# A change to a kernel

A Trainium2 kernel in Tile for eight cores. Each change is traced through the code before it is run; then its result is given, and at the end why.

## The kernel

This version passes the check below. Parts that the changes do not touch are left out, as marked.

~~~python
import numpy as np
import concourse.bass as bass
import concourse.tile as tile
from concourse import mybir
from concourse.kernels.custom_comms.mesh import tile_mesh_allgather_device
BF = mybir.dt.bfloat16
F32 = mybir.dt.float32
AF = mybir.ActivationFunctionType
OP = mybir.AluOpType
AX = mybir.AxisListType
GROUPS = [list(range(8))]
NT = 19
NC = 146
L = 16
WARM = 24
# ... lines 16 to 21 stand in the diff
def kernel(tc, ins, outs):
    nc = tc.nc
    out = outs[0]
    V, S, G, PE, SY = nc.vector, nc.scalar, nc.gpsimd, nc.tensor, nc.sync
    from contextlib import ExitStack
    es = ExitStack()
    cst = es.enter_context(tc.sbuf_pool(name="cst", bufs=1))
    gw = es.enter_context(tc.sbuf_pool(name="gw", bufs=2))
    prc_x = ExitStack()
    prc = prc_x.enter_context(tc.sbuf_pool(name="prc", bufs=1))
# ... lines 32 to 38 stand in the diff
    def T(shape, dt=BF, name=None):
        pool = late[0] if name in TML else prp if name in TMP else prc if name in TMC or name.startswith("x3_") else cst
        return pool.tile(shape, dt, name=name)
    import ml_dtypes
    ident_np = np.eye(128, dtype=np.float32)
    ident_d = nc.inline_tensor(ident_np.astype(ml_dtypes.bfloat16), name="k_ident")
    mask_np = np.zeros((2, 128, 2), dtype=np.float32)
    mask_np[1, :, 0] = 1.0
    mask_np[0, :, 1] = 1.0
    mask_d = nc.inline_tensor(mask_np, name="k_mask")
    ident = T([128, 128], name="ident")
    bas_b = T([128, 2, 3], name="bas_b")
    wsp = T([128, 2, 768], name="wsp")
    wba = T([128, 2, 256], name="wba")
    S.dma_start(out=bas_b[:], in_=ins["L0_tok_bases"].rearrange("(t p) k -> p t k", p=128))
    S.dma_start(out=ident[:], in_=ident_d[:, :])
    S.dma_start(out=wsp[:], in_=ins["L0_tok_W_spline"].rearrange("(t p) k -> p t k", p=128))
    S.dma_start(out=wba[:], in_=ins["L0_tok_W_base"].rearrange("(t p) k -> p t k", p=128))
    pid = SY.partition_id()
    half = pid % 2
    x = ins["x"][0].rearrange("c h w -> c (h w)").rearrange("(t p) n -> p t n", p=128)
    xr = T([128, 2, 2080], name="xr")
# ... lines 61 to 70 stand in the diff
    G.dma_start(out=gpre[:], in_=ins["L0_attn_g_pre"].rearrange("(t p) -> p t", p=128))
    htx = T([128, 2, 256], name="htx")
    txt = ins["txt"][0]
    SY.dma_start(out=htx[:], in_=txt[bass.ds(half * 256, 256), :].rearrange("(u p) e -> p u e", p=128))
    hx = T([64, 256], name="hx")
    SY.dma_start(out=hx[32:64, :], in_=txt[224:256, :])
    memk = T([128, 4], name="memk")
    SY.dma_start(out=memk[:], in_=ins["L0_attn_mem_kv"][0].rearrange("h d n -> (h d) n"))
    memv = T([128, 4], name="memv")
    SY.dma_start(out=memv[:], in_=ins["L0_attn_mem_kv"][1].rearrange("h d n -> (h d) n"))
    mask = T([128, 2], F32, name="mask")
    SY.dma_start(out=mask[:], in_=mask_d[bass.ds(half, 1), :, :].rearrange("o p k -> (o p) k"))
    wout = T([128, 256], name="wout")
    SY.dma_start(out=wout[:], in_=ins["L0_attn_w_out"][:, :])
    gout = T([128, 256], name="gout")
    SY.dma_start(out=gout[:], in_=ins["L0_attn_g_out"][:].partition_broadcast(128))
    bout = T([128, 256], name="bout")
    SY.dma_start(out=bout[:], in_=ins["L0_attn_b_out"][:].partition_broadcast(128))
    wih_n = T([128, 8, 256], name="wih_n")
    SY.dma_start(out=wih_n[:], in_=ins["L0_ffn_W_ih"].rearrange("(t p) k -> p t k", p=128))
    whh_n = T([128, 8, 256], name="whh_n")
    SY.dma_start(out=whh_n[:], in_=ins["L0_ffn_W_hh"].rearrange("(t p) k -> p t k", p=128))
    bihh = T([128, 2, 8], name="bihh")
    SY.dma_start(out=bihh[:, 0, :], in_=ins["L0_ffn_b_ih"].rearrange("(t p) -> p t", p=128))
    SY.dma_start(out=bihh[:, 1, :], in_=ins["L0_ffn_b_hh"].rearrange("(t p) -> p t", p=128))
    wl = T([128, 2, 2], name="wl")
    for l in range(2):
        SY.dma_start(out=wl[:, l, :], in_=ins["L0_ffn_W_lin"][l].rearrange("(t p) -> p t", p=128))
    bl = T([128, 2], name="bl")
    SY.dma_start(out=bl[:], in_=ins["L0_ffn_b_lin"][:].partition_broadcast(128))
# ... lines 101 to 116 stand in the diff
        return ps.tile(shape, dt, name=tag, tag=tag, bufs=bufs)
    def keep_warm(n):
# ... lines 119 to 127 stand in the diff
            k, ct = kk // 2, kk % 2
            for et in range(2):
                if k < 3:
                    src = wsp[:, et, ct * 384:(ct + 1) * 384].rearrange("p (c k) -> p k c", k=3)[:, k, :]
                else:
# ... lines 133 to 149 stand in the diff
    xnT = T([128, 2, NT * 128], name="xnT")
    kmx = T([128, 10], F32, name="kmx")
# ... lines 152 to 435 stand in the diff
            for u in range(2):
                for ct in range(2):
                    (S.copy if ct else V.tensor_copy)(out=x3T[:, :, ct, 132 + 8 * u:140 + 8 * u],
                                                      in_=pt[:, u, ct, :].rearrange("p (c s) -> p s c", s=16))
        else:
            for ct in range(2):
# ... lines 442 to 480 stand in the diff
        S.activation(X[g][:, 0].rearrange("p t c -> p (t c)"), gp[g][:, 0:2 * w], AF.Tanh)
        sgt = gw.tile([128, 3, 2, w], BF, name=f"sgt{g}")
        ng = 2 if k < XONLY - 1 else 3
        S.activation(sgt[:, 0:ng].rearrange("p j t c -> p (j t c)"), gp[g][:, 2 * w:(2 + 2 * ng) * w], AF.Sigmoid)
        return sgt
    def product(k, g, sgt):
        a, b = GCOL[g]
        tt_ = gw.tile([128, 2, 2, b - a], BF, name=f"tt{g}")
        V.tensor_tensor(tt_[:], sgt[:, 0:2], X[g][:], OP.mult)
        return tt_
    def state(k, g, tt_):
        a, b = GCOL[g]
        X[g] = new_x(g)
        V.tensor_tensor(X[g][:, 1], tt_[:, 0], tt_[:, 1], OP.add)
    def hidden(k, g, sgt):
        d, s = steps[k]
        a, b = GCOL[g]
        th = gw.tile([128, 2, b - a], BF, name=f"th{g}")
        S.activation(th[:], X[g][:, 1], AF.Tanh)
        if k >= WARM:
            hn = Hs[:, s, :, a:b]
        elif k == WARM - 1:
            hn = h0s[:, :, a:b]
        else:
            hn = gw.tile([128, 2, b - a], BF, name=f"h{g}")[:]
        V.tensor_tensor(hn, sgt[:, 2], th[:], OP.mult)
        if k == WARM - 1:
            if g == 0:
                V.tensor_scalar(h0s[:, :, 0:1], h0s[:, :, 0:1], mask[:, 0:1], None, OP.mult)
                V.tensor_scalar(X[g][:, 1, :, 0:1], X[g][:, 1, :, 0:1], mask[:, 0:1], None, OP.mult)
            G.tensor_copy(out=c0s[:, :, a:b], in_=X[g][:, 1])
        if k == WARM + 15:
            G.tensor_copy(out=c1s[:, :, a:b], in_=X[g][:, 1])
        hprev[g] = hn
    def cell(k, g):
        sgt = gates(k, g)
        tt_ = product(k, g, sgt)
        state(k, g, tt_)
        if k >= XONLY - 1:
            hidden(k, g, sgt)
    late_h = [None]
    def slot(k, g):
        xpart(k, g)
        hpart(k, g)
        sgt = gates(k, g)
        tt_ = product(k, g, sgt)
        if late_h[0] is not None:
            hidden(*late_h[0])
        state(k, g, tt_)
        late_h[0] = (k, g, sgt)
    def flush():
        hidden(*late_h[0])
        late_h[0] = None
    def account(s):
        dl = lp.tile([128, NC], F32, name="ct", bufs=2)
        for ct in range(2):
            PE.matmul(dl[:], wlr[:, ct, :], Hs[:, s, ct, :], start=ct == 0, stop=ct == 1)
        w = gw.tile([128, 2, NC], BF, name="w")
        V.scalar_tensor_tensor(w[:], dl[:].unsqueeze(1).to_broadcast([128, 2, NC]), thr[:, 0:1], Hs[:, s], OP.is_gt, OP.mult)
        G.tensor_tensor(Ss[:, s + 1], Ss[:, s], w[:], OP.add)
    def partial(t, a, extra=None):
        ob = lp.tile([128, 256], F32, name="co", bufs=3)
        for ct in range(2):
            dst = ob[:, ct * 128:(ct + 1) * 128]
            for i in range(3):
                PE.matmul(dst, a[ct][i], dg[:, i, ct, :], start=ct == 0 and i == 0, stop=False, skip_group_check=True)
            if extra is not None:
                PE.matmul(dst, extra[ct], ident[:], start=False, stop=False, skip_group_check=True)
        V.tensor_tensor(op[:, t, :], ob[:], h2[:, t, :], OP.add)
# ... lines 550 to 575 stand in the diff
    evo = evp.tile([128, 8, 18 * 256], BF, name="evo")
    Hs = T([128, 16, 2, NC], name="Hs")
    Ss = T([128, 17, 2, NC], name="Ss")
    G.memset(Ss[:, 0], 0.0)
    c1s = T([128, 2, NC], name="c1s")
    op = T([128, 18, 256], name="op")
    ev2 = T([128, 8, 260], F32, name="ev2")
    pay2 = T([128, 260], F32, name="pay2")
    cc_x = ExitStack()
    cc = cc_x.enter_context(tc.collective(replica_groups=GROUPS, shared_outs=[evo[:], ev2[:]], sems=6))
    incs = {}
    def send(q, dst, src):
        incs[q] = (cc.remote_dma_broadcast_einops(dst, src, remote_sem=cc.sems[q], repeat="R p f -> S p R f"), dst)
    def send_tiles(q, a, b):
        send(q, evo[:, :, a * 256:b * 256], op[:, a:b, :].rearrange("p t e -> p (t e)"))
    with tc.manual_schedule(engines=MAN):
        for k in range(WARM, K):
            s = steps[k][1]
            for g in range(NG):
                slot(k, g)
# ... lines 596 to 608 left out
    for ct in range(2):
# ... lines 610 to 612 left out
    V.tensor_copy(out=pay2[:, 256:258], in_=ce[:, :, 0, 128])
    V.tensor_copy(out=pay2[:, 258:260], in_=ce[:, :, 1, 16])
# ... lines 615 to 619 left out
    for ct in range(2):
        V.tensor_scalar(kx[:, ct], ce[:, ct, 1, 0:16].unsqueeze(2).to_broadcast([128, 16, 16]), fmb[:, ct:ct + 1], None, OP.mult)
        for i, src in enumerate((Hs[:, :, ct, 130:146], Ss[:, 0:16, ct, 130:146], Ss[:, 1:17, ct, 130:146])):
# ... lines 623 to 636 left out
    V.tensor_copy(out=car[:, :, 1, 0, :], in_=tt[:, :, 0, 0, :])
# ... lines 638 to 651 left out
        V.tensor_copy(out=kb[:, r, 1], in_=ksr[:, r, 1, :].unsqueeze(2).to_broadcast([128, 2, 128]))
# ... lines 653 to 655 left out
        S.copy(out=kT[:, r, :], in_=kp2[:])
# ... lines 657 to 663 left out
        S.dma_start(out=out[b, 4096 + hf * 256:4096 + (hf + 1) * 256, :].rearrange("(u p) e -> p u e", p=128), in_=tv)
    es.close()
~~~

## The check

Each version is built for the chip and then run in the instruction-level simulator with its race detector on. The run must end, and the outputs must be finite and agree with the reference within bounds. A version can fail by a data race, a semaphore race, a deadlock, NaN or inf, wrong values, a read of memory that it has not written, or a refusal by the build. The simulator fills memory that was never written with NaN and refuses most reads of bytes that still belong to an earlier tile. Tile gives a tile its slot at its first write; tiles of one tag take their slots in the order in which the code first writes them, while other ready work may be reordered; a deadlock over slots is found when the kernel is built.

## Change 1, to the kernel above

~~~diff
--- before.py
+++ after.py
@@ -16,6 +16,13 @@
 XONLY = 8
 GATE = (4, 5, 0, 1, 2, 3, 6, 7)
 GCOL = ((0, 49), (49, 98), (98, 146))
+QT0 = 45.0
+BT0 = 48.5
+CT0 = 67.5
+CTS = (0, 2.2, 3.6, 7.0, 10.6, 14.2, 17.8, 22.5, 27.5, 32.5)
+XTS = (9.8, 11.3, 13.3, 14.8, 16.9, 18.4, 20.5, 22.0)
+HT0 = 24.2
+SLOT = 0.87
 def input_shard_spec():
     b = ("core_a", "core_b")
     return {"x": (b, None, None, None), "txt": (b, None, None)}
@@ -32,7 +39,7 @@
     pre = ExitStack()
     prp = pre.enter_context(tc.sbuf_pool(name="prp", bufs=1))
     TMP = {"xr", "wsp", "wba", "wqkv_n", "htx", "hx", "wih_n", "whh_n", "wt", "sg", "sgb", "xnT", "vv", "ek", "sgh",
-           "wih_p", "gout", "gout16", "bd", "wr", "ma", "bout", "wout", "hb"}
+           "wih_p", "gout", "gout16", "bd", "tba", "tb2", "wr", "ma", "bout", "wout", "hb"}
     TMC = {"hy", "qT", "mcat", "n2", "mv2"}
     TML = {"Hs", "Ss", "op", "ev2", "pay2", "ce", "oneb", "kx", "htt", "car", "tot", "kb", "kT", "c1s"}
     late = []
@@ -61,10 +68,9 @@
     SY.dma_start(out=xr[:, 0, 32:2080], in_=x[:, 0, bass.ds(half * 2048, 2048)])
     SY.dma_start(out=xr[:, :, 0:32], in_=x[:, :, bass.ds((1 - half) * 2048 + 2016, 32)])
     SY.dma_start(out=xr[:, 1, 32:2080], in_=x[:, 1, bass.ds(half * 2048, 2048)])
-    tbias = T([128, 256], name="tbias")
-    G.memset(tbias[:], 0.0)
-    G.dma_start(out=tbias[0:1, :], in_=ins["L0_tok_b_spline"][None, :])
-    G.dma_start(out=tbias[1:2, :], in_=ins["L0_tok_b_base"][None, :])
+    tba = T([128, 2, 256], name="tba")
+    G.dma_start(out=tba[:, 0, :], in_=ins["L0_tok_b_spline"][:].partition_broadcast(128))
+    G.dma_start(out=tba[:, 1, :], in_=ins["L0_tok_b_base"][:].partition_broadcast(128))
     wqkv_n = T([128, 2, 384], name="wqkv_n")
     G.dma_start(out=wqkv_n[:], in_=ins["L0_attn_w_qkv"].rearrange("(t p) k -> p t k", p=128))
     gpre = T([128, 2], name="gpre")
@@ -101,16 +107,23 @@
     att = T([128, 2, 2], name="att")
     SY.dma_start(out=att[:, 0, :], in_=ins["L0_ffn_fw_att"][0].rearrange("(t p) -> p t", p=128))
     SY.dma_start(out=att[:, 1, :], in_=ins["L0_ffn_bw_att"][0].rearrange("(t p) -> p t", p=128))
-    bas = T([128, 2, 3], F32, name="bas")
-    V.tensor_copy(out=bas[:], in_=bas_b[:])
+    plan = []
+    def at(t, fn, *a):
+        plan.append((t, len(plan), fn, a))
     ones = T([128, 128], name="ones")
     V.memset(ones[:], 1.0)
     zero = T([128, 512], name="zero")
-    G.memset(zero[:], 0.0)
+    V.memset(zero[:], 0.0)
     onec = T([128, 1], name="onec")
     V.memset(onec[:], 1.0)
     nhalf = T([128, 8], F32, name="nhalf")
-    G.memset(nhalf[:], -0.5)
+    V.memset(nhalf[:], -0.5)
+    mv = T([128, NT + 1, 2], F32, name="mv")
+    bd = T([128, 3, 128], name="bd")
+    V.memset(bd[:], 0.0)
+    tb2 = T([128, 256], F32, name="tb2")
+    at(17.6, lambda: V.tensor_tensor(tb2[:], tba[:, 0, :], tba[:, 1, :], OP.add))
+    bas = T([128, 2, 3], F32, name="bas")
     psx = ExitStack()
     ps = psx.enter_context(tc.psum_pool(name="ps", bufs=1))
     def P(tag, shape, bufs, dt=F32):
@@ -119,9 +132,10 @@
         wz = P("cx", [128, 512], 1)
         for i in range(n):
             PE.matmul(wz[:], zero[:, 0:128], zero[:], start=True, stop=True, skip_group_check=True)
-    keep_warm(16)
+    at(10.0, keep_warm, 18)
+    at(13.0, lambda: V.tensor_copy(out=bas[:], in_=bas_b[:]))
     wt = T([128, 8, 256], name="wt")
-    for q in range(4):
+    def prep_wt(q):
         pt = P("pt", [128, 2, 256], 2, BF)
         for i in range(2):
             kk = q * 2 + i
@@ -133,17 +147,19 @@
                     src = wba[:, et, ct * 128:(ct + 1) * 128]
                 PE.transpose(pt[:, i, et * 128:(et + 1) * 128], src, ident[:])
         V.tensor_copy(out=wt[:, q * 2:(q + 1) * 2, :], in_=pt[:])
+    for q in range(4):
+        at(16.0 + 0.5 * q, prep_wt, q)
     wr = T([128, 2, 384], name="wr")
     gpre32 = T([128, 2], F32, name="gpre32")
-    V.tensor_copy(out=gpre32[:], in_=gpre[:])
-    for ct in range(2):
-        V.tensor_scalar(wr[:, ct, 0:128], wqkv_n[:, ct, 0:128], gpre32[:, ct:ct + 1], None, OP.mult)
-        V.tensor_scalar(wr[:, ct, 128:256], wqkv_n[:, ct, 256:384], gpre32[:, ct:ct + 1], None, OP.mult)
-        V.tensor_scalar(wr[:, ct, 256:384], wqkv_n[:, ct, 128:256], gpre32[:, ct:ct + 1], None, OP.mult)
+    def prep_wr():
+        V.tensor_copy(out=gpre32[:], in_=gpre[:])
+        for ct in range(2):
+            V.tensor_scalar(wr[:, ct, 0:128], wqkv_n[:, ct, 0:128], gpre32[:, ct:ct + 1], None, OP.mult)
+            V.tensor_scalar(wr[:, ct, 128:256], wqkv_n[:, ct, 256:384], gpre32[:, ct:ct + 1], None, OP.mult)
+            V.tensor_scalar(wr[:, ct, 256:384], wqkv_n[:, ct, 128:256], gpre32[:, ct:ct + 1], None, OP.mult)
+    at(19.0, prep_wr)
     sg = T([128, 8, 16, 130], name="sg")
     xv = xr[:].rearrange("p t (c s) -> p t s c", s=16)
-    mv = T([128, NT + 1, 2], F32, name="mv")
-    V.memset(mv[:], 1.0)
     hsc = T([128, 2, NT + 1], F32, name="hsc")
     hb = T([128, NT, 256], name="hb")
     hy = T([128, NT, 256], name="hy")
@@ -152,284 +168,389 @@
     qT = T([128, NT * 128], name="qT")
     vv = T([128, NT, 128], name="vv")
     wk = pre.enter_context(tc.sbuf_pool(name="wk", bufs=4))
+    hrc = {t: hb[:, t, :] for t in range(16)}
+    hrc.update({16: htx[:, 0, :], 17: htx[:, 1, :], 18: hx[:, :]})
     def rows(t):
         return 64 if t == 18 else 128
-    last_pow = [None]
-    def ln_pair(tiles, hsrc):
-        n = len(tiles)
-        t0 = tiles[0]
-        r = rows(t0)
-        for i, t in enumerate(tiles):
-            st = wk.tile([128, 6], F32, name="st", bufs=8)
-            V.bn_stats(out=st[:r, :], in_=hsrc[i])
-            V.bn_aggr(out=mv[:r, t, :], in_=st[:r, :])
+    def bases(a, b):
+        for ct in range(2):
+            sgb = wk.tile([128, 2, 130], BF, name="sgb")
+            S.activation(sgb[:], xv[:, ct, a:b, :], AF.Sigmoid)
+            G.tensor_tensor(sg[:, 6 + ct, a:b, :], sgb[:], xv[:, ct, a:b, :], OP.mult)
+            for k in range(3):
+                S.activation(sg[:, k * 2 + ct, a:b, :], xv[:, ct, a:b, :], AF.Sigmoid, scale=bas[:, ct, k:k + 1])
+    st = {}
+    def tok_tile(dst, lhs):
+        for kk in range(8):
+            PE.matmul(dst, lhs(kk), wt[:, kk, :], start=kk == 0, stop=kk == 7)
+    def tok(p):
+        hp = P("hp", [128, 2, 256], 2)
+        for i in range(2):
+            tok_tile(hp[:, i, :], lambda kk: sg[:, kk, 2 * p + i, 2:130])
+        st["hp", p] = hp
+    def tok_out(p):
+        V.tensor_tensor(hb[:, 2 * p:2 * p + 2, :], st.pop(("hp", p))[:], tb2[:].unsqueeze(1).to_broadcast([128, 2, 256]), OP.add)
+    sgh = T([128, 8, 32], name="sgh")
+    def halo_gather():
+        G.tensor_copy(out=sgh[:].rearrange("p k (j s) -> p k s j", j=2), in_=sg[:, :, :, 0:2])
+    def halo_tok():
+        hp = P("hp", [128, 2, 256], 2)
+        tok_tile(hp[0:32, 0, :], lambda kk: sgh[:, kk, :])
+        st["hp", "h"] = hp
+    def halo_out():
+        V.tensor_tensor(hx[0:32, :], st.pop(("hp", "h"))[0:32, 0, :], tb2[0:32, :], OP.add)
+    def ln_stats(tiles):
+        n, t0, r = len(tiles), tiles[0], rows(tiles[0])
+        for t in tiles:
+            s6 = wk.tile([128, 6], F32, name="st", bufs=8)
+            V.bn_stats(out=s6[:r, :], in_=hrc[t])
+            V.bn_aggr(out=mv[:r, t, :], in_=s6[:r, :])
         tmp = wk.tile([128, 2, 2], F32, name="tmp")
         V.tensor_scalar(tmp[:r, 0, 0:n], mv[:r, t0:t0 + n, 1], 1e-5, None, OP.add)
         V.tensor_scalar(tmp[:r, 1, 0:n], mv[:r, t0:t0 + n, 1], 1e-30, None, OP.max)
+        st["tmp", t0] = tmp
+    def ln_pow(tiles):
+        n, t0, r = len(tiles), tiles[0], rows(tiles[0])
         pw = wk.tile([128, 2, 2], F32, name="pw")
-        last_pow[0] = G.tensor_tensor(pw[:r, :, 0:n], tmp[:r, :, 0:n], nhalf[:r, 0:4].rearrange("p (a b) -> p a b", b=2)[:, :, 0:n], OP.pow)
+        G.tensor_tensor(pw[:r, :, 0:n], st.pop(("tmp", t0))[:r, :, 0:n],
+                        nhalf[:r, 0:4].rearrange("p (a b) -> p a b", b=2)[:, :, 0:n], OP.pow)
+        st["pw", t0] = pw
+    def ln_apply(tiles):
+        n, t0, r = len(tiles), tiles[0], rows(tiles[0])
+        pw = st.pop(("pw", t0))
         s2 = wk.tile([128, 2], F32, name="s2")
         V.scalar_tensor_tensor(s2[:r, 0:n], pw[:r, 0, 0:n], 1.6e13, pw[:r, 1, 0:n], OP.mult, OP.min)
+        xs = []
         V.tensor_scalar(hsc[:r, 0, t0:t0 + n], pw[:r, 0, 0:n], 1.0, None, OP.add)
         V.scalar_tensor_tensor(hsc[:r, 1, t0:t0 + n], mv[:r, t0:t0 + n, 0], -1.0, pw[:r, 0, 0:n], OP.mult, OP.mult)
-        pt = P("pt", [128, 2, 2, 128], 2, BF)
         for i, t in enumerate(tiles):
             xn = wk.tile([128, 256], BF, name="xn", bufs=4)
-            V.tensor_scalar(xn[:r, :], hsrc[i], mv[:r, t, 0:1], s2[:r, i:i + 1], OP.subtract, OP.mult)
+            V.tensor_scalar(xn[:r, :], hrc[t], mv[:r, t, 0:1], s2[:r, i:i + 1], OP.subtract, OP.mult)
+            xs.append(xn)
+        st["xn", t0] = xs
+    def ln_tr(tiles):
+        t0, r = tiles[0], rows(tiles[0])
+        pt = P("pt", [128, 2, 2, 128], 2, BF)
+        for i, xn in enumerate(st.pop(("xn", t0))):
             for ct in range(2):
                 PE.transpose(pt[:, ct, i, 0:r], xn[:r, ct * 128:(ct + 1) * 128], ident[:r, :r])
-        w = r * n
-        S.copy(out=xnT[:, :, t0 * 128:t0 * 128 + w], in_=pt[:].rearrange("p t i c -> p t (i c)")[:, :, 0:w])
-    def kmax_pair(g, t0):
+        st["pt", t0] = pt
+    def ln_out(tiles, on_act):
+        t0, r = tiles[0], rows(tiles[0])
+        w = r * len(tiles)
+        (S.copy if on_act else V.tensor_copy)(out=xnT[:, :, t0 * 128:t0 * 128 + w],
+                                              in_=st.pop(("pt", t0))[:].rearrange("p t i c -> p t (i c)")[:, :, 0:w])
+    def kmax_mm(p):
         kp = P("kp", [128, 256], 1)
         for ct in range(2):
-            PE.matmul(kp[:], wr[:, ct, 256:384], xnT[:, ct, t0 * 128:t0 * 128 + 256], start=ct == 0, stop=ct == 1)
-        V.tensor_reduce(out=kmx[:, g:g + 1], in_=kp[:], axis=AX.X, op=OP.max)
-    qn_ = [0]
-    def q_pair(tiles):
-        qn_[0] += 1
-        t0 = tiles[0]
-        n = len(tiles)
-        r = rows(t0)
-        qv = P(("qq", "qv")[qn_[0] % 2], [128, 2, 128], 1)
-        for i, t in enumerate(tiles):
+            PE.matmul(kp[:], wr[:, ct, 256:384], xnT[:, ct, p * 256:p * 256 + 256], start=ct == 0, stop=ct == 1)
+        st["kp", p] = kp
+    def kmax(p):
+        V.tensor_reduce(out=kmx[:, p:p + 1], in_=st.pop(("kp", p))[:], axis=AX.X, op=OP.max)
+    def hy_tile(t):
+        r = rows(t)
+        S.activation(hy[:r, t, :], hrc[t], AF.Identity, bias=hsc[:r, 1, t:t + 1], scale=hsc[:r, 0, t:t + 1])
+    def ln_at(t, tiles, on_act, p=None):
+        at(t, ln_stats, tiles)
+        at(t + 1.1, ln_pow, tiles)
+        at(t + 2.2, ln_apply, tiles)
+        at(t + 3.1, ln_tr, tiles)
+        at(t + 3.7, ln_out, tiles, on_act)
+        if p is not None:
+            at(t + 4.3, kmax_mm, p)
+            at(t + 4.8, kmax, p)
+    for p in range(8):
+        at(15.0 + 2.85 * p, bases, 2 * p, 2 * p + 2)
+        b0 = 19.4 + 2.9 * p
+        at(b0, tok, p)
+        at(b0 + 2.7, tok_out, p)
+        ln_at(b0 + 3.3, [2 * p, 2 * p + 1], p >= 6, p)
+    ln_at(17.0, [16, 17], False, 8)
+    at(42.0, halo_gather)
+    at(44.0, halo_tok)
+    at(44.8, halo_out)
+    ln_at(45.4, [18], True)
+    for i, t in enumerate((16, 17, 8, 9, 0, 1, 2, 3, 4, 5, 6, 7, 10, 11, 12, 13, 18, 14, 15)):
+        at(40.0 + 0.95 * i, hy_tile, t)
+    def q_mm(i, tiles):
+        r = rows(tiles[0])
+        qv = P(("qq", "qv")[i % 2], [128, 2, 256], 1)
+        for j, t in enumerate(tiles):
             for ct in range(2):
-                PE.matmul(qv[:r, i, :], xnT[:, ct, t * 128:t * 128 + r], wr[:, ct, 0:128], start=ct == 0, stop=ct == 1)
+                PE.matmul(qv[:r, j, 0:128], xnT[:, ct, t * 128:t * 128 + r], wr[:, ct, 0:128], start=ct == 0, stop=ct == 1)
+        st["q", i] = qv
+    def q_max(i, tiles):
+        n, r = len(tiles), rows(tiles[0])
         qm = wk.tile([128, 8], F32, name="qm")
-        qsrc = qv[:r, 0:n, :].rearrange("p i (h d) -> p i h d", d=32)
+        qsrc = st["q", i][:r, 0:n, 0:128].rearrange("p i (h d) -> p i h d", d=32)
         V.tensor_reduce(out=qm[:r, 0:4 * n].rearrange("p (i h) -> p i h", h=4), in_=qsrc, axis=AX.X, op=OP.max)
         qs = wk.tile([128, 2, 4, 32], BF, name="qs")
         V.tensor_tensor(qs[:r, 0:n], qsrc,
                         qm[:r, 0:4 * n].rearrange("p (i h) -> p i h", h=4).unsqueeze(3).to_broadcast([r, n, 4, 32]), OP.subtract)
+        st["q", i] = qs
+    def q_exp(i, tiles):
+        n, r = len(tiles), rows(tiles[0])
         eq = wk.tile([128, 2, 4, 32], BF, name="eq")
-        S.activation(eq[:r, 0:n], qs[:r, 0:n], AF.Exp)
+        S.activation(eq[:r, 0:n], st["q", i][:r, 0:n], AF.Exp)
+        st["q", i] = eq
+    def q_sum(i, tiles):
+        n, r = len(tiles), rows(tiles[0])
         qsum = wk.tile([128, 8], F32, name="qsum")
-        V.tensor_reduce(out=qsum[:r, 0:4 * n], in_=eq[:r, 0:n].rearrange("p i h d -> p (i h) d"), axis=AX.X, op=OP.add)
+        V.tensor_reduce(out=qsum[:r, 0:4 * n], in_=st["q", i][:r, 0:n].rearrange("p i h d -> p (i h) d"), axis=AX.X, op=OP.add)
         qrec = wk.tile([128, 8], F32, name="qrec")
         V.reciprocal(qrec[:r, 0:4 * n], qsum[:r, 0:4 * n])
+        st["qr", i] = qrec
+    def q_norm(i, tiles):
+        n, r = len(tiles), rows(tiles[0])
         qn = wk.tile([128, 2, 128], BF, name="qn")
-        G.tensor_tensor(qn[:r, 0:n].rearrange("p i (h d) -> p (i h) d", d=32), eq[:r, 0:n].rearrange("p i h d -> p (i h) d"),
-                        qrec[:r, 0:4 * n].unsqueeze(2).to_broadcast([r, 4 * n, 32]), OP.mult)
-        qtp = P(("kp", "cx")[qn_[0] % 2], [128, 256], 1, BF)
-        for i, t in enumerate(tiles):
-            PE.transpose(qtp[:, i * 128:i * 128 + r], qn[:r, i, :], ident[:r, :r])
-        w = r * n
-        S.copy(out=qT[:, t0 * 128:t0 * 128 + w], in_=qtp[:, 0:w])
-    def hy_pair(tiles, hsrc):
+        G.tensor_tensor(qn[:r, 0:n].rearrange("p i (h d) -> p (i h) d", d=32), st["q", i][:r, 0:n].rearrange("p i h d -> p (i h) d"),
+                        st.pop(("qr", i))[:r, 0:4 * n].unsqueeze(2).to_broadcast([r, 4 * n, 32]), OP.mult)
+        st["q", i] = qn
+    def q_tr(i, tiles):
+        r = rows(tiles[0])
+        qtp = P("pt", [128, 256], 2, BF)
+        for j, t in enumerate(tiles):
+            PE.transpose(qtp[:, j * 128:j * 128 + r], st["q", i][:r, j, :], ident[:r, :r])
+        st["q", i] = qtp
+    def q_out(i, tiles):
         t0 = tiles[0]
-        n = len(tiles)
-        r = rows(t0)
-        for i, t in enumerate(tiles):
-            S.activation(hy[:r, t, :], hsrc[i], AF.Identity, bias=hsc[:r, 1, t:t + 1], scale=hsc[:r, 0, t:t + 1])
-    def tok_tile(dst, lhs):
-        r = dst.shape[0]
-        for kk in range(8):
-            PE.matmul(dst, lhs(kk), wt[:, kk, :], start=kk == 0, stop=False)
-        PE.matmul(dst, ones[:, 0:r], tbias[:], start=False, stop=True)
-    def bases(a, b):
-        for ct in range(2):
-            sgb = wk.tile([128, 4, 130], BF, name="sgb")
-            S.activation(sgb[:, 0:b - a], xv[:, ct, a:b, :], AF.Sigmoid)
-            G.tensor_tensor(sg[:, 6 + ct, a:b, :], sgb[:, 0:b - a], xv[:, ct, a:b, :], OP.mult)
-            for k in range(3):
-                S.activation(sg[:, k * 2 + ct, a:b, :], xv[:, ct, a:b, :], AF.Sigmoid, scale=bas[:, ct, k:k + 1])
-    hrc = {t: hb[:, t, :] for t in range(16)}
-    hrc.update({16: htx[:, 0, :], 17: htx[:, 1, :], 18: hx[:, :]})
-    for a, b in ((0, 2), (2, 4), (4, 8), (8, 12), (12, 16)):
-        bases(a, b)
-    for g in range(4):
-        if g == 1:
-            ln_pair([16, 17], [hrc[16], hrc[17]])
-            kmax_pair(8, 16)
-        for pr in (2 * g, 2 * g + 1):
-            t0 = 2 * pr
-            hp = P(("hp", "hp", "qv")[pr % 3], [128, 2, 256], (2, 2, 1)[pr % 3])
-            for i in range(2):
-                tok_tile(hp[:, i, :], lambda kk: sg[:, kk, t0 + i, 2:130])
-            (V.tensor_copy if g < 2 else S.copy)(out=hb[:, t0:t0 + 2, :], in_=hp[:])
-            ln_pair([t0, t0 + 1], [hb[:, t0, :], hb[:, t0 + 1, :]])
-            kmax_pair(pr, t0)
-            if g >= 2:
-                hy_pair([t0, t0 + 1], [hrc[t0], hrc[t0 + 1]])
-    wz = P("cx", [128, 512], 1)
-    for i in range(16):
-        PE.matmul(wz[:, 0:256], zero[:, 0:128], xnT[:, 1, 12 * 128:14 * 128], start=True, stop=True, skip_group_check=True)
+        w = rows(t0) * len(tiles)
+        S.copy(out=qT[:, t0 * 128:t0 * 128 + w], in_=st.pop(("q", i))[:, 0:w])
+    for i, tiles in enumerate([[16, 17], [8, 9], [10, 11], [0, 1], [2, 3], [4, 5], [6, 7], [12, 13], [18], [14, 15]]):
+        b0 = QT0 + 1.3 * i
+        for dt_, fn in ((0, q_mm), (0.5, q_max), (1.3, q_exp), (1.75, q_sum), (2.35, q_norm), (3.1, q_tr), (3.5, q_out)):
+            at(b0 + dt_, fn, i, tiles)
     m3 = T([128, 3], F32, name="m3")
     s3 = T([128, 3], F32, name="s3")
     nm3 = T([128, 2], F32, name="nm3")
-    V.tensor_reduce(out=m3[:, 2:3], in_=memk[:], axis=AX.X, op=OP.max)
-    V.tensor_scalar(nm3[:, 0:1], m3[:, 2:3], -1.0, None, OP.mult)
     ekm = T([128, 4], name="ekm")
-    S.activation(ekm[:], memk[:], AF.Exp, bias=nm3[:, 0:1])
-    V.tensor_reduce(out=s3[:, 2:3], in_=ekm[:], axis=AX.X, op=OP.add)
-    mt = P("pt", [4, 2, 128], 2, BF)
-    PE.transpose(mt[:, 0, :], ekm[:], ident[:])
-    PE.transpose(mt[:, 1, :], memv[:], ident[:])
     mts = T([4, 2, 128], name="mts")
-    V.tensor_copy(out=mts[:], in_=mt[:])
-    cm = P("kp", [128, 128], 1)
-    PE.matmul(cm[:], mts[:, 1, :], mts[:, 0, :], start=True, stop=True)
-    bd = T([128, 3, 128], name="bd")
-    V.memset(bd[:], 0.0)
-    for h in range(4):
-        sl = slice(32 * h, 32 * h + 32)
-        V.tensor_copy(out=bd[sl, 2, sl], in_=cm[sl, sl])
     gout16 = T([128, 256], F32, name="gout16")
-    V.tensor_scalar(gout16[:], gout[:], 16.0, None, OP.mult)
+    def mem_a():
+        V.tensor_reduce(out=m3[:, 2:3], in_=memk[:], axis=AX.X, op=OP.max)
+        V.tensor_scalar(nm3[:, 0:1], m3[:, 2:3], -1.0, None, OP.mult)
+        V.tensor_scalar(gout16[:], gout[:], 16.0, None, OP.mult)
+    def mem_b():
+        S.activation(ekm[:], memk[:], AF.Exp, bias=nm3[:, 0:1])
+    def mem_c():
+        V.tensor_reduce(out=s3[:, 2:3], in_=ekm[:], axis=AX.X, op=OP.add)
+        mt = P("pt", [4, 2, 128], 2, BF)
+        PE.transpose(mt[:, 0, :], ekm[:], ident[:])
+        PE.transpose(mt[:, 1, :], memv[:], ident[:])
+        st["mt"] = mt
+    def mem_d():
+        V.tensor_copy(out=mts[:], in_=st.pop("mt")[:])
+    def mem_e():
+        cm = P("kp", [128, 128], 1)
+        PE.matmul(cm[:], mts[:, 1, :], mts[:, 0, :], start=True, stop=True)
+        st["cm"] = cm
+    def mem_f():
+        cm = st.pop("cm")
+        for h in range(4):
+            sl = slice(32 * h, 32 * h + 32)
+            V.tensor_copy(out=bd[sl, 2, sl], in_=cm[sl, sl])
+    for t, fn in ((57.0, mem_a), (57.4, mem_b), (58.0, mem_c), (58.7, mem_d), (59.4, mem_e), (60.0, mem_f)):
+        at(t, fn)
     pay = T([128, 34], F32, name="pay")
     mneg = T([128, 1], name="mneg")
-    V.tensor_reduce(out=mneg[:], in_=kmx[:, 0:9], axis=AX.X, op=OP.max, negate=True)
-    V.tensor_scalar(pay[:, 32:33], mneg[:], -1.0, None, OP.mult)
     mdg = T([128, 128], name="mdg")
     mneg32 = T([128, 1], F32, name="mneg32")
-    V.tensor_copy(out=mneg32[:], in_=mneg[:])
-    V.tensor_scalar(mdg[:], ident[:], mneg32[:], None, OP.mult)
     ek = T([128, 18, 128], name="ek")
-    cx = P("cx", [128, 130], 1)
-    for pr in range(9):
-        t0 = 2 * pr
-        kv = P(("hp", "hp", "qv")[pr % 3], [128, 2, 256], (2, 2, 1)[pr % 3])
+    ev1 = T([128, 8, 34], F32, name="ev1")
+    def warm_b():
+        wz = P("cx", [128, 512], 1)
+        for i in range(10):
+            PE.matmul(wz[:, 0:256], zero[:, 0:128], xnT[:, 1, 12 * 128:14 * 128], start=True, stop=True, skip_group_check=True)
+    def k_max():
+        V.tensor_reduce(out=mneg[:], in_=kmx[:, 0:9], axis=AX.X, op=OP.max, negate=True)
+        V.tensor_copy(out=mneg32[:], in_=mneg[:])
+        V.tensor_scalar(mdg[:], ident[:], mneg32[:], None, OP.mult)
+        V.tensor_scalar(pay[:, 32:33], mneg[:], -1.0, None, OP.mult)
+        st["cx"] = P("cx", [128, 130], 1)
+    def kv_mm(p):
+        kv = P("hp", [128, 2, 256], 2)
         for i in range(2):
-            t = t0 + i
+            t = 2 * p + i
             for ct in range(2):
                 PE.matmul(kv[:, i, :], xnT[:, ct, t * 128:(t + 1) * 128], wr[:, ct, 128:384],
                           start=i == 0 and ct == 0, stop=False, skip_group_check=True)
             PE.matmul(kv[:, i, 128:256], ones[:], mdg[:], start=False, stop=i == 1, skip_group_check=True)
-        S.activation(ek[:, t0:t0 + 2, :], kv[:, :, 128:256], AF.Exp)
-        S.copy(out=vv[:, t0:t0 + 2, :], in_=kv[:, :, 0:128])
-        for t in (t0, t0 + 1):
+        st["kv", p] = kv
+    def kv_act(p):
+        kv = st.pop(("kv", p))
+        S.activation(ek[:, 2 * p:2 * p + 2, :], kv[:, :, 128:256], AF.Exp)
+        V.tensor_copy(out=vv[:, 2 * p:2 * p + 2, :], in_=kv[:, :, 0:128])
+    def ctx_mm(p):
+        cx = st["cx"]
+        for t in (2 * p, 2 * p + 1):
             PE.matmul(cx[:, 0:128], vv[:, t, :], ek[:, t, :], start=t == 0, stop=t == 17, skip_group_check=True)
             PE.matmul(cx[:, 128:129], ek[:, t, :], onec[:], start=False, stop=t == 17, skip_group_check=True)
-    for h in range(4):
-        sl = slice(32 * h, 32 * h + 32)
-        V.tensor_copy(out=pay[sl, 0:32], in_=cx[sl, sl])
-    V.tensor_copy(out=pay[:, 33:34], in_=cx[:, 128:129])
-    ev1 = T([128, 8, 34], F32, name="ev1")
-    tile_mesh_allgather_device(tc, ev1[:], pay[:], "R p f -> S p R f", replica_groups=GROUPS)
+    def ctx_out():
+        cx = st.pop("cx")
+        for h in range(4):
+            sl = slice(32 * h, 32 * h + 32)
+            V.tensor_copy(out=pay[sl, 0:32], in_=cx[sl, sl])
+        V.tensor_copy(out=pay[:, 33:34], in_=cx[:, 128:129])
+        tile_mesh_allgather_device(tc, ev1[:], pay[:], "R p f -> S p R f", replica_groups=GROUPS)
+    at(BT0 - 4.0, warm_b)
+    at(BT0, k_max)
+    for p in range(9):
+        b0 = BT0 + 0.6 + 0.88 * p
+        at(b0, kv_mm, p)
+        at(b0 + 1.0, kv_act, p)
+        at(b0 + 2.0, ctx_mm, p)
+    at(BT0 + 0.6 + 0.88 * 8 + 2.6, ctx_out)
     bsum = T([128, 8], F32, name="bsum")
-    V.tensor_tensor(bsum[:], bihh[:, 0, :], bihh[:, 1, :], OP.add)
     wih_p = T([128, 8, 256], name="wih_p")
     w0c = T([128, 8], F32, name="w0c")
-    V.tensor_copy(out=w0c[:], in_=wih_n[:, :, 0])
-    for j in range(0, 8, 2):
-      with tc.issue_after(last_pow[0].ins):
-        G.tensor_tensor(wih_p[:, j:j + 2, :], wih_n[:, j:j + 2, :], w0c[:, j:j + 2].unsqueeze(2).to_broadcast([128, 2, 256]), OP.subtract)
-    V.tensor_copy(out=wih_p[:, :, 0], in_=bsum[:])
     wihT = T([128, 2, 1024], name="wihT")
     whhT = T([128, 2, 1024], name="whhT")
-    for dst, src in ((wihT, wih_p), (whhT, whh_n)):
-        for ct in range(2):
-            for j in range(0, 8, 4):
-                pt = P("pt", [128, 512], 2, BF)
-                for i in range(4):
-                    PE.transpose(pt[:, i * 128:(i + 1) * 128], src[:, j + i, ct * 128:(ct + 1) * 128], ident[:])
-                V.tensor_copy(out=dst[:, ct, j * 128:(j + 4) * 128], in_=pt[:])
     wlr = T([128, 2, 128], name="wlr")
-    for ct in range(2):
-      with tc.issue_after(last_pow[0].ins):
-        G.tensor_tensor(wlr[:, ct, :], wl[:, 1, ct:ct + 1].to_broadcast([128, 128]), wl[:, 0, ct:ct + 1].to_broadcast([128, 128]), OP.subtract)
     thr = T([128, 1], F32, name="thr")
-    V.tensor_tensor(thr[:], bl[:, 0:1], bl[:, 1:2], OP.subtract)
     att32 = T([128, 2, 2], F32, name="att32")
-    V.tensor_copy(out=att32[:], in_=att[:])
     fmb = T([128, 2], F32, name="fmb")
-    V.tensor_tensor(fmb[:], att32[:, 0, :], att32[:, 1, :], OP.subtract)
     dg = T([128, 3, 2, 128], name="dg")
     nbw = T([128, 2], F32, name="nbw")
-    V.tensor_scalar(nbw[:], att32[:, 1, :], -1.0, None, OP.mult)
-    for ct in range(2):
+    def lw_small():
+        V.tensor_tensor(bsum[:], bihh[:, 0, :], bihh[:, 1, :], OP.add)
+        V.tensor_copy(out=w0c[:], in_=wih_n[:, :, 0])
+        V.tensor_tensor(thr[:], bl[:, 0:1], bl[:, 1:2], OP.subtract)
+        V.tensor_copy(out=att32[:], in_=att[:])
+        V.tensor_tensor(fmb[:], att32[:, 0, :], att32[:, 1, :], OP.subtract)
+        V.tensor_scalar(nbw[:], att32[:, 1, :], -1.0, None, OP.mult)
+    def lw_sub(j):
+        G.tensor_tensor(wih_p[:, j:j + 2, :], wih_n[:, j:j + 2, :], w0c[:, j:j + 2].unsqueeze(2).to_broadcast([128, 2, 256]), OP.subtract)
+    def lw_bias():
+        V.tensor_copy(out=wih_p[:, :, 0], in_=bsum[:])
+    def lw_tr(i):
+        src, dst = ((wih_p, wihT), (whh_n, whhT))[i // 4]
+        ct, j = (i // 2) % 2, 4 * (i % 2)
+        pt = P("pt", [128, 512], 2, BF)
+        for n in range(4):
+            PE.transpose(pt[:, n * 128:(n + 1) * 128], src[:, j + n, ct * 128:(ct + 1) * 128], ident[:])
+        V.tensor_copy(out=dst[:, ct, j * 128:(j + 4) * 128], in_=pt[:])
+    def lw_dg(ct):
         V.tensor_scalar(dg[:, 0, ct, :], ident[:], 2.0, None, OP.mult)
         V.tensor_scalar(dg[:, 1, ct, :], ident[:], att32[:, 0, ct:ct + 1], None, OP.mult)
         V.tensor_scalar(dg[:, 2, ct, :], ident[:], nbw[:, ct:ct + 1], None, OP.mult)
-    CORD = [[16, 17], [18], [8, 9], [10, 11], [12, 13], [14, 15], [0, 1], [2, 3], [4, 5], [6, 7]]
-    hp = P("hp", [128, 2, 256], 2)
-    sgh = T([128, 8, 32], name="sgh")
-    G.tensor_copy(out=sgh[:].rearrange("p k (j s) -> p k s j", j=2), in_=sg[:, :, :, 0:2])
-    tok_tile(hp[0:32, 0, :], lambda kk: sgh[:, kk, :])
-    V.tensor_copy(out=hx[0:32, :], in_=hp[0:32, 0, :])
-    ln_pair([18], [hx[:, :]])
-    for tiles in CORD:
-        q_pair(tiles)
-    for tiles in ([16, 17], [18], [0, 1], [2, 3], [4, 5], [6, 7]):
-        hy_pair(tiles, [hrc[t] for t in tiles])
-    pidv = V.partition_id()
-    pr2 = T([128, 2, 34], F32, name="pr2")
-    V.tensor_copy(out=pr2[:], in_=ev1[:, bass.ds((pidv // 2) * 2, 2), :])
-    V.tensor_copy(out=m3[:, 0:2], in_=pr2[:, :, 32])
-    V.tensor_copy(out=s3[:, 0:2], in_=pr2[:, :, 33])
-    V.tensor_reduce(out=nm3[:, 1:2], in_=m3[:], axis=AX.X, op=OP.max, negate=True)
-    a3 = T([128, 3], F32, name="a3")
-    S.activation(a3[:], m3[:], AF.Exp, bias=nm3[:, 1:2])
-    t3 = T([128, 3], F32, name="t3")
-    V.tensor_tensor(t3[:], a3[:], s3[:], OP.mult)
-    ssum = T([128, 2], F32, name="ssum")
-    V.tensor_reduce(out=ssum[:, 0:1], in_=t3[:], axis=AX.X, op=OP.add)
-    V.reciprocal(ssum[:, 1:2], ssum[:, 0:1])
-    coef = T([128, 3], F32, name="coef")
-    V.tensor_scalar(coef[:], a3[:], ssum[:, 1:2], 32.0 ** -0.5, OP.mult, OP.mult)
-    for h in range(4):
-        sl = slice(32 * h, 32 * h + 32)
-        V.tensor_copy(out=bd[sl, 0:2, sl], in_=pr2[sl, :, 0:32])
-    mp = [P(tg, [128, 256], n) for tg, n in (("hp", 2), ("qv", 1), ("hp", 2))]
-    for i in range(3):
-        PE.matmul(mp[i][:], bd[:, i, :], wout[:], start=True, stop=True)
-    ma = T([128, 256], F32, name="ma")
-    V.tensor_scalar(ma[:], mp[2][:], coef[:, 2:3], None, OP.mult)
-    V.scalar_tensor_tensor(ma[:], bout[:], 0.25, ma[:], OP.mult, OP.add)
-    V.scalar_tensor_tensor(ma[:], mp[0][:], coef[:, 0:1], ma[:], OP.mult, OP.add)
+    def lw_lin(ct):
+        G.tensor_tensor(wlr[:, ct, :], wl[:, 1, ct:ct + 1].to_broadcast([128, 128]), wl[:, 0, ct:ct + 1].to_broadcast([128, 128]), OP.subtract)
+    at(44.0, lw_small)
+    for i in range(4):
+        at(46.6 + 1.3 * i, lw_sub, 2 * i)
+    at(54.0, lw_bias)
+    for ct in range(2):
+        at(52.5 + 1.3 * ct, lw_lin, ct)
+        at(62.2 + ct, lw_dg, ct)
+    for i in range(8):
+        at(58.6 + 0.55 * i, lw_tr, i)
+    def merge_kv():
+        pidv = V.partition_id()
+        pr2 = T([128, 2, 34], F32, name="pr2")
+        V.tensor_copy(out=pr2[:], in_=ev1[:, bass.ds((pidv // 2) * 2, 2), :])
+        V.tensor_copy(out=m3[:, 0:2], in_=pr2[:, :, 32])
+        V.tensor_copy(out=s3[:, 0:2], in_=pr2[:, :, 33])
+        V.tensor_reduce(out=nm3[:, 1:2], in_=m3[:], axis=AX.X, op=OP.max, negate=True)
+        a3 = T([128, 3], F32, name="a3")
+        S.activation(a3[:], m3[:], AF.Exp, bias=nm3[:, 1:2])
+        t3 = T([128, 3], F32, name="t3")
+        V.tensor_tensor(t3[:], a3[:], s3[:], OP.mult)
+        ssum = T([128, 2], F32, name="ssum")
+        V.tensor_reduce(out=ssum[:, 0:1], in_=t3[:], axis=AX.X, op=OP.add)
+        V.reciprocal(ssum[:, 1:2], ssum[:, 0:1])
+        coef = T([128, 3], F32, name="coef")
+        V.tensor_scalar(coef[:], a3[:], ssum[:, 1:2], 32.0 ** -0.5, OP.mult, OP.mult)
+        for h in range(4):
+            sl = slice(32 * h, 32 * h + 32)
+            V.tensor_copy(out=bd[sl, 0:2, sl], in_=pr2[sl, :, 0:32])
+        mp = [P(tg, [128, 256], n) for tg, n in (("hp", 2), ("qv", 1), ("hp", 2))]
+        for i in range(3):
+            PE.matmul(mp[i][:], bd[:, i, :], wout[:], start=True, stop=True)
+        ma = T([128, 256], F32, name="ma")
+        V.tensor_scalar(ma[:], mp[2][:], coef[:, 2:3], None, OP.mult)
+        V.scalar_tensor_tensor(ma[:], bout[:], 0.25, ma[:], OP.mult, OP.add)
+        V.scalar_tensor_tensor(ma[:], mp[0][:], coef[:, 0:1], ma[:], OP.mult, OP.add)
+        V.scalar_tensor_tensor(mcat[:, 0:256], mp[1][:], coef[:, 1:2], ma[:], OP.mult, OP.add)
+        V.tensor_tensor(mcat[:, 256:512], mcat[:, 0:256], gout16[:], OP.mult)
     mcat = T([128, 512], name="mcat")
-    V.scalar_tensor_tensor(mcat[:, 0:256], mp[1][:], coef[:, 1:2], ma[:], OP.mult, OP.add)
-    V.tensor_tensor(mcat[:, 256:512], mcat[:, 0:256], gout16[:], OP.mult)
+    at(CT0 - 2.0, merge_kv)
     h2 = T([128, NT, 256], name="h2")
     x3T = T([128, 16, 2, 148], name="x3T")
     n2 = T([128, 20], F32, name="n2")
     x3s = [T([128, 256], name=f"x3_{i}") for i in range(6)]
     for i in range(6):
         V.memset(x3s[i][:, 0:1], 1.0)
-    xi = [0]
     mv2 = T([128, NT + 1, 2], F32, name="mv2")
-    psx.close()
-    pre.close()
-    wc = prc_x.enter_context(tc.sbuf_pool(name="wc", bufs=4))
+    NG = len(GCOL)
     lpx = ExitStack()
-    lp = lpx.enter_context(tc.psum_pool(name="lp", bufs=1))
-    gp = [lp.tile([128, 512], F32, name=f"gp{g}") for g in range(len(GCOL))]
-    def c_pair(tiles):
-        n = len(tiles)
-        t0 = tiles[0]
-        r = rows(t0)
-        ops = []
+    gp = []
+    pools = {}
+    def switch():
+        psx.close()
+        pre.close()
+        pools["wc"] = prc_x.enter_context(tc.sbuf_pool(name="wc", bufs=4))
+        pools["lp"] = lpx.enter_context(tc.psum_pool(name="lp", bufs=1))
+        gp.extend(pools["lp"].tile([128, 512], F32, name=f"gp{g}") for g in range(NG))
+    CORD = [[16, 17], [18], [8, 9], [10, 11], [12, 13], [14, 15], [0, 1], [2, 3], [4, 5], [6, 7]]
+    seq = [t for tiles in CORD for t in tiles]
+    def c_mm(tiles):
+        r = rows(tiles[0])
         for t in tiles:
-            if xi[0] + len(ops) < 3:
-                op_ = gp[xi[0] + len(ops)]
-            else:
-                op_ = lp.tile([128, 512], F32, name="co", bufs=3)
+            n = seq.index(t)
+            op_ = gp[n] if n < NG else pools["lp"].tile([128, 512], F32, name="co", bufs=3)
             PE.matmul(op_[:r, :], qT[:, t * 128:t * 128 + r], mcat[:], start=True, stop=True)
-            jk = wc.tile([128, 256], BF, name="jk")
-            S.activation(jk[:r, :], op_[:r, 0:256], AF.Square, accum_out=n2[:r, t:t + 1])
-            ops.append(op_)
-        so = wc.tile([128, 2, 2], F32, name="so")
+            st["co", t] = op_
+    def c_sq(tiles):
+        r = rows(tiles[0])
+        for t in tiles:
+            jk = pools["wc"].tile([128, 256], BF, name="jk")
+            S.activation(jk[:r, :], st["co", t][:r, 0:256], AF.Square, accum_out=n2[:r, t:t + 1])
+    def c_max(tiles):
+        n, t0, r = len(tiles), tiles[0], rows(tiles[0])
+        so = pools["wc"].tile([128, 2, 2], F32, name="so")
         V.tensor_scalar(so[:r, 0, 0:n], n2[:r, t0:t0 + n], 1e-24, None, OP.max)
+        st["so", t0] = so
+    def c_pow(tiles):
+        n, t0, r = len(tiles), tiles[0], rows(tiles[0])
+        so = st["so", t0]
         G.tensor_tensor(so[:r, 1, 0:n], so[:r, 0, 0:n], nhalf[:r, 0:n], OP.pow)
+    def c_h2(tiles):
+        n, t0, r = len(tiles), tiles[0], rows(tiles[0])
+        so = st.pop(("so", t0))
         for i, t in enumerate(tiles):
-            V.scalar_tensor_tensor(h2[:r, t, :], ops[i][:r, 256:512], so[:r, 1, i:i + 1], hy[:r, t, :], OP.mult, OP.add)
-            st = wc.tile([128, 6], F32, name="st", bufs=8)
-            V.bn_stats(out=st[:r, :], in_=h2[:r, t, :])
-            V.bn_aggr(out=mv2[:r, t, :], in_=st[:r, :])
-        rs = wc.tile([128, 2, 2], F32, name="rs")
+            V.scalar_tensor_tensor(h2[:r, t, :], st.pop(("co", t))[:r, 256:512], so[:r, 1, i:i + 1], hy[:r, t, :], OP.mult, OP.add)
+        for i, t in enumerate(tiles):
+            s6 = pools["wc"].tile([128, 6], F32, name="st", bufs=8)
+            V.bn_stats(out=s6[:r, :], in_=h2[:r, t, :])
+            V.bn_aggr(out=mv2[:r, t, :], in_=s6[:r, :])
+        rs = pools["wc"].tile([128, 2, 2], F32, name="rs")
         V.tensor_scalar(rs[:r, 0, 0:n], mv2[:r, t0:t0 + n, 1], 1e-5, None, OP.add)
+        st["rs", t0] = rs
+    def c_pow2(tiles):
+        n, t0, r = len(tiles), tiles[0], rows(tiles[0])
+        rs = st["rs", t0]
         G.tensor_tensor(rs[:r, 1, 0:n], rs[:r, 0, 0:n], nhalf[:r, 0:n], OP.pow)
-        pt = lp.tile([128, 2, 2, 128], BF, name="ct", bufs=2)
-        for i, t in enumerate(tiles):
-            x3 = x3s[xi[0] % 6]
-            xi[0] += 1
+    def c_x3(tiles):
+        t0, r = tiles[0], rows(tiles[0])
+        rs = st.pop(("rs", t0))
+        for i, t in reversed(list(enumerate(tiles))):
+            x3 = x3s[seq.index(t) % 6]
             if i:
                 V.scalar_tensor_tensor(rs[:r, 0, i:i + 1], mv2[:r, t, 0:1], -1.0, rs[:r, 1, i:i + 1], OP.mult, OP.mult)
                 S.activation(x3[:r, 1:256], h2[:r, t, 1:256], AF.Identity, bias=rs[:r, 0, i:i + 1], scale=rs[:r, 1, i:i + 1])
             else:
                 V.tensor_scalar(x3[:r, 1:256], h2[:r, t, 1:256], mv2[:r, t, 0:1], rs[:r, 1, i:i + 1], OP.subtract, OP.mult)
+    def c_tr(tiles):
+        t0, r = tiles[0], rows(tiles[0])
+        pt = pools["lp"].tile([128, 2, 2, 128], BF, name="ct", bufs=2)
+        for i, t in enumerate(tiles):
+            x3 = x3s[seq.index(t) % 6]
             for ct in range(2):
                 PE.transpose(pt[:, i, ct, 0:r], x3[:r, ct * 128:(ct + 1) * 128], ident[:r, :r])
+        st["ct", t0] = pt
+    def c_out(tiles):
+        t0 = tiles[0]
+        pt = st.pop(("ct", t0))
         if t0 < 16:
             S.copy(out=x3T[:, t0:t0 + 2, :, 2:130], in_=pt[:])
         elif t0 == 16:
@@ -442,39 +563,40 @@
                 im = pt[:, 0, ct, 0:32].rearrange("p (j s) -> p s j", j=2)
                 tx = pt[:, 0, ct, 32:64].rearrange("p (j s) -> p s j", j=2)
                 V.tensor_copy(out=x3T[:, :, ct, 0:2], in_=im)
-                hsel = wc.tile([128, 16, 2], F32, name="hsel")
+                hsel = pools["wc"].tile([128, 16, 2], F32, name="hsel")
                 V.tensor_scalar(hsel[:], im, mask[:, 1:2], None, OP.mult)
                 V.scalar_tensor_tensor(x3T[:, :, ct, 130:132], tx, mask[:, 0:1], hsel[:], OP.mult, OP.add)
+    at(CT0 - 0.01, switch)
+    for t, tiles in zip(CTS, CORD):
+        for dt_, fn in ((0, c_mm), (0.3, c_sq), (1.2, c_max), (1.4, c_pow), (2.2, c_h2), (3.9, c_pow2), (4.7, c_x3), (5.4, c_tr), (5.9, c_out)):
+            at(CT0 + t + dt_, fn, tiles)
     h0s = T([128, 2, NC], name="h0s")
     c0s = T([128, 2, NC], name="c0s")
-    NG = len(GCOL)
     steps = [(2, s) for s in range(8, 16)] + [(1, s) for s in range(16)] + [(0, s) for s in range(16)]
     steps = steps[len(steps) - WARM - 16:]
     hprev = [None] * NG
     X = [None] * NG
-    last_pe = [None]
+    def new_x(g):
+        a, b = GCOL[g]
+        return gw.tile([128, 2, 2, b - a], BF, name=f"X{g}", bufs=3)
+    for g in range(NG):
+        X[g] = new_x(g)
+        V.memset(X[g][:, 1], 0.0)
     def xpart(k, g):
         d, s = steps[k]
         a, b = GCOL[g]
         w = b - a
-        with tc.issue_after(last_pe[0]) if last_pe[0] is not None else ExitStack():
-            for n, j in enumerate(GATE[:6] if k < XONLY - 1 else GATE):
-                for ct in range(2):
-                    ins_ = PE.matmul(gp[g][:, n * w:(n + 1) * w], wihT[:, ct, j * 128:(j + 1) * 128], x3T[:, s, ct, 2 - d + a:2 - d + b],
-                                     start=(n == 0 and ct == 0), stop=(k < XONLY and ct == 1), skip_group_check=True)
-        last_pe[0] = ins_.ins
+        for n, j in enumerate(GATE[:6] if k < XONLY - 1 else GATE):
+            for ct in range(2):
+                PE.matmul(gp[g][:, n * w:(n + 1) * w], wihT[:, ct, j * 128:(j + 1) * 128], x3T[:, s, ct, 2 - d + a:2 - d + b],
+                          start=(n == 0 and ct == 0), stop=(k < XONLY and ct == 1), skip_group_check=True)
     def hpart(k, g):
         a, b = GCOL[g]
         w = b - a
-        with tc.issue_after(last_pe[0]):
-            for n, j in enumerate(GATE):
-                for ct in range(2):
-                    ins_ = PE.matmul(gp[g][:, n * w:(n + 1) * w], whhT[:, ct, j * 128:(j + 1) * 128], hprev[g][:, ct, :],
-                                     start=False, stop=ct == 1, skip_group_check=True)
-        last_pe[0] = ins_.ins
-    def new_x(g):
-        a, b = GCOL[g]
-        return gw.tile([128, 2, 2, b - a], BF, name=f"X{g}", bufs=3)
+        for n, j in enumerate(GATE):
+            for ct in range(2):
+                PE.matmul(gp[g][:, n * w:(n + 1) * w], whhT[:, ct, j * 128:(j + 1) * 128], hprev[g][:, ct, :],
+                          start=False, stop=ct == 1, skip_group_check=True)
     def gates(k, g):
         a, b = GCOL[g]
         w = b - a
@@ -550,26 +672,26 @@
     def img_partial(t):
         partial(t, [[Hs[:, t, ct, 0:128], Ss[:, t, ct, 0:128], Ss[:, t + 1, ct, 0:128]] for ct in range(2)])
     K = len(steps)
-    order = CORD[2:]
-    for tiles in CORD[:3]:
-        c_pair(tiles)
-    for g in range(NG):
-        X[g] = new_x(g)
-        V.memset(X[g][:, 1], 0.0)
+    sv = {}
+    for k in range(WARM):
+        for g in range(NG):
+            if k < XONLY:
+                b0 = CT0 + XTS[k] + 0.45 * g
+            else:
+                b0 = CT0 + HT0 + SLOT * (3 * (k - XONLY) + g)
+            at(b0 - 0.4, xpart, k, g)
+            if k >= XONLY:
+                at(b0, hpart, k, g)
+            at(b0 + 0.66, lambda k, g: sv.__setitem__((k, g), gates(k, g)), k, g)
+            at(b0 + 1.2, lambda k, g: sv.__setitem__((k, g, 1), product(k, g, sv[k, g])), k, g)
+            at(b0 + 1.5, lambda k, g: state(k, g, sv.pop((k, g, 1))), k, g)
+            if k >= XONLY - 1:
+                at(b0 + 1.76, lambda k, g: hidden(k, g, sv.pop((k, g))), k, g)
     MAN = {mybir.EngineType.PE, mybir.EngineType.Activation, mybir.EngineType.DVE}
-    for k in range(14):
-        if k % 2 == 0 and k // 2 + 1 < len(order):
-            c_pair(order[k // 2 + 1])
-        for g in range(NG):
-            xpart(k, g)
-            if k >= XONLY:
-                hpart(k, g)
-            cell(k, g)
-    with tc.manual_schedule(engines=MAN):
-        for k in range(14, WARM):
-            for g in range(NG):
-                slot(k, g)
-        flush()
+    with tc.manual_schedule(engines=MAN | {mybir.EngineType.Pool}):
+        for t, n, fn, a in sorted(plan, key=lambda e: e[:2]):
+            fn(*a)
+    lp = pools["lp"]
     prc_x.close()
     evp = es.enter_context(tc.sbuf_pool(name="evp", bufs=1))
     late.append(evp)
~~~

### Trace

1. Hunks in order.
- Constants `QT0`, `BT0`, `CT0`, `CTS`, `XTS`, `HT0`, `SLOT` are added.
- `tba`/`tb2` (pool `prp`) replace `tbias`, and the token bias moves from a ones-matmul to a DVE add.
- Memsets of `zero`, `nhalf` and `bd` are on DVE and early; `mv` loses its memset.
- `at(t, fn, *a)` collects closures; `keep_warm`, `prep_wt` and `prep_wr` become entries.
- LN, token, q, memory and kv/context are split into stages passing tiles through `st`; late weights and merge become entries that do not use `st`. PSUM tags: `hp` 2, `pt` 2, `kp`, `qq`, `qv`, `cx` 1 each.
- `switch` closes `psx` and `pre` and opens `wc` and `lp` (`gp` 3, `co` 3, `ct` 2).
- `c_pair` becomes nine stages.
- `issue_after` is dropped; the first 24 LSTM steps join the plan.
- The plan is sorted by time and emitted under `manual_schedule` on PE, Activation, DVE and Pool.

2. The governing fact is `for t, n, fn, a in sorted(plan, key=lambda e: e[:2]): fn(*a)`. The number is only a sort key. Dependencies are tracked from instructions as they are traced, so a reader emitted before its writer does not wait for that writer; the writer waits for the reader instead. Each reader must therefore sort after its writer.

3. Bias and removed memset. `tb2` is written at 17.6; the first `tok_out` is at 19.4 + 2.7 = 22.1. `tba` is fully written by two broadcast DMAs. The add in `tok_out` has one PSUM input and one SBUF input, which is legal. `mv` is read only at `[:r, t]` after `bn_aggr` of that tile; column 19 is unread. For tile 18, `hx[0:32]` comes from `halo_out` at 44.8 and rows 32 to 63 from DMA, before `ln_stats` at 45.4. Closed.

4. Token stage. `bases(0)` is at 15.0, `tok(0)` at 19.4, the last `prep_wt` at 17.5. For p = 7, `bases` is 34.95, `tok` 39.7, `tok_out` 42.4, LN 43.0, `ln_out` 46.7, `kmax` 47.8. `k_max` at 48.5 follows all nine `kmx` columns. `halo_gather` at 42.0 follows the last `bases`. Closed by those times.

5. Attention. `q_mm` i = 0 reads tiles 16, 17 at 45.0, written at 20.7; i = 8 reads tile 18 at 55.4, written at 49.1; i = 9 reads 14, 15 at 56.7, written at 46.7. `kv_mm(7)` at 55.26 is also late enough. `hy_tile(8)` is at 41.9 and its `hsc` comes at 36.5; `hy_tile(18)` at 55.2 follows 47.6. `ctx_out` at 58.74 follows `ctx_mm(8)` at 58.14. `merge_kv` at 65.5 follows `mem_f` at 60.0. No reader is ahead here.

6. Late weights and the pool change. `lw_sub` ends at 50.5, `lw_bias` is 54.0, `lw_tr` runs 58.6 to 62.45. Nothing that reads a `prp` tile sorts after `switch` at 67.49. The banks sum to 8 before and 3 + 3 + 2 = 8 after. Closed.

7. Can `pt`, with two slots, block? `mem_c` takes one at 58.0 and `mem_d` frees it on DVE at 58.7. `q_tr(8)` takes the other at 58.5 and `q_out(8)` frees it on Activation at 58.9. `lw_tr(0)` at 58.6 wants a third, and its own DVE copy is ahead of `mem_d` in the fixed DVE order. If the slot must be that of `mt`, PE waits for `mem_d`, which waits behind a copy that waits for PE: a cycle. If any freed slot will do, `q_out(8)` frees one on Activation independently and the chain proceeds. The printed lines do not settle which slot is chosen; free-pool allocation favours progress. Possible, not certain.

8. Other rotations. `hp` for kv: `kv_act(p)` at +1.0 precedes `kv_mm(p+2)` at +1.76. `qq`/`qv` are read 0.5 after writing. `co`: [8, 9] are released at CT0 + 5.8, before [10, 11] start at 7.0; later gaps are wider. `gp` used by tiles 16, 17, 18 is released by CT0 + 4.4. `sgt` with two slots: `hidden` at +1.76 precedes the next `gates` at 2.16. These close.

9. Does `x3T` reach `xpart` in time? `steps` has 40 entries and `steps[0]` is (2, 8). `xpart(0, 0)` reads `x3T[:, s, ct, 2 - d + a:2 - d + b]`, that is `x3T[:, 8, ct, 0:49]`. Columns 0:2 come from tile 18, emitted at CT0 + 2.2 + 5.9 = 75.6. Columns 2:49 come from `S.copy(out=x3T[:, t0:t0 + 2, :, 2:130], in_=pt[:])` with `t0` = 8.

10. Times for that copy and reader. [8, 9] is `CORD[2]`, so `CTS[2]` = 3.6, and `c_out` has offset 5.9: 67.5 + 3.6 + 5.9 = 77.0. For k = 0, g = 0, `b0` = 67.5 + 9.8 = 77.3 and `at(b0 - 0.4, xpart, k, g)` gives 76.9. The reader sorts 0.1 before the writer, far beyond rounding. Group 1 reads at 77.35, after it.

11. Could something else have filled those bytes? `x3T` is in `cst`, a `bufs=1` pool, with no memset. Only `c_out` writes it, and the earlier `c_out` calls fill columns 132:148 for [16, 17] and 0:2 and 130:132 for [18]. So the first 16 × 49-column matmuls of group 0 read 47 unwritten columns of slot 8. Tile orders the later copy behind the read, so this is no race; it happens on every schedule.

12. Remaining trips. k = 2 reads slot 10 at CT0 + 12.9, equal on paper to `c_out([10, 11])`; k = 4 and 6 tie likewise at 16.5 and 20.1, so floating rounding decides them and they may repeat the fault. k = 8 at 23.8 follows [0, 1] at 23.7; k = 10, 12, 14 at 29.02, 34.24, 39.46 follow 28.4, 33.4, 38.4. Those close.

13. Weighing. The certain fault is step 11: PE reads never-written `x3T` columns, which hold NaN and would also poison the gates if not stopped at the read. The `pt` cycle of step 7 would come earlier, at the build, but depends on the slot choice. The forecast is a read of unwritten memory in `xpart(0, 0)`, with NaN or a slot deadlock as the alternatives.

Verdict before the run: it reads memory that it has not written, or goes out of bounds (chance of passing: 5 in 100).

### Result

The version read memory that it had not written, or went out of bounds.

~~~text
concourse.bass_interp.WorkerFailure: Worker process crashed during simulation: 1 (exit code 1), 2 (exit code 1), 3 (exit code 1), 4 (exit code 1), 5 (exit code 1), 6 (exit code 1), 7 (exit code 1), 8 (exit code 1)
Worker 1 raised RuntimeError: Attempt to read data for sbuf tensor x3T_214 (id: 73) accessed memory that's partially uninitialized
(The other workers' errors are in this exception's `raised`, and on stderr.)
~~~

## Trying a fix

Steps 9 to 11 found this fault. Worker 1's message names `x3T` (214 and 73 only label the tensor); "partially" fits columns 0:2 written and 2:49 not. `XTS` must put the even readers after their `c_out`; step 12's ties at k = 2, 4 and 6 need the same.

~~~diff
--- before.py
+++ after.py
@@ -21,5 +21,5 @@
 CT0 = 67.5
 CTS = (0, 2.2, 3.6, 7.0, 10.6, 14.2, 17.8, 22.5, 27.5, 32.5)
-XTS = (9.8, 11.3, 13.3, 14.8, 16.9, 18.4, 20.5, 22.0)
+XTS = (10.0, 11.3, 13.5, 14.8, 17.1, 18.4, 20.7, 22.0)
 HT0 = 24.2
 SLOT = 0.87
~~~

Group 0's `xpart` for k = 0, 2, 4, 6 now sorts at `CT0` + 9.6, 13.1, 16.7, 20.3, after `c_out` at 9.5, 12.9, 16.5, 20.1. The shortest step stays 1.3, so the next `xpart` follows `gates` and the next `gates` follows `state`. Slot counts are unchanged, and the first build passed, so step 7's `pt` cycle did not occur. What remains is a fault hidden behind the stopped simulation, in the exchange or the later steps. Chance of passing: 80 in 100.

The patched version passed the check.

The run confirms the diagnosis, though not on a chip, and the patch cures the fault. "The shortest step stays 1.3" is false: it was 1.5 and is now 1.3. "`XTS` must" is too strong: earlier `CTS` entries could serve too. No run tested the k = 2, 4 and 6 entries alone.

## Why change 1 failed

Under `for t, n, fn, a in sorted(plan, key=lambda e: e[:2])` the time tags decide program order, and Tile draws dependencies from that order. Before the change, `for tiles in CORD[:3]: c_pair(tiles)` stood ahead of the first `xpart`.

A chip would be harmed too: by the code's order the matmuls would take whatever bytes lay in SBUF, and the copy would land behind them.

The trace in hindsight. The forecast was right, by the right cause. Steps 9 and 10 decided it.

Step 11 has a false count: "the first 16 × 49-column matmuls of group 0". At k = 0, `GATE[:6]` with two `ct` gives 12.

Step 8 pairs `hidden` at +1.76 with a next `gates` at 2.16, but 2.16 follows an early step, which runs no `hidden`; after k = 7, the first step with one, the next `gates` comes at 2.86, so its conclusion stands.

Step 7's slot doubt over `pt` rested on a guess about which slot Tile hands out. The failing version was built and reached simulation, and the patched version keeps the same `pt` stages, so that doubt is settled: no build deadlock.

Step 12's ties at k = 2, 4 and 6 stay open for the failing version; the patched version has none of them, its reads sorting 0.2 behind their writes.

To carry over. Where a change lets numeric time tags fix the emission order, compute the tag of every first read and of the write that fills those exact columns, offsets included; a difference of 0.1 the wrong way leaves the read with no writer to wait for.
